# A change to a kernel

A Trainium2 kernel in Tile for eight cores. Each change is traced through the code before it is run; then its result is given, and at the end why.

## The inputs

From the reference program:

~~~python
kernel_name = 'mk_adj_preln_d2_adj_512_5e125e'
~~~

The reference program's inputs, by name, type and shape, before any split over the cores:

~~~text
x: bfloat16 [128, 128, 512]
adj: bfloat16 [128, 128, 128]
L0_gnn_W1: bfloat16 [1024, 512]
L0_gnn_b1: bfloat16 [1024]
L0_gnn_gamma: bfloat16 [1024]
L0_gnn_beta: bfloat16 [1024]
L0_gnn_W2: bfloat16 [512, 1024]
L0_gnn_b2: bfloat16 [512]
L1_gnn_W: bfloat16 [512, 1024]
~~~

## The kernel

This version passes the check below.

~~~python
from contextlib import ExitStack
import concourse.bass as bass
from concourse import mybir
from concourse.libnrt import get_dma_mask_from_physical, logical_to_physical_core_id
from concourse.masks import make_identity
BF = mybir.dt.bfloat16
F32 = mybir.dt.float32
ALU = mybir.AluOpType
ACTF = mybir.ActivationFunctionType
AX = mybir.AxisListType
ENG = mybir.EngineType
P = 128
NB = 16
NP = NB // 2
D = 512
DH = 1024
KD = D // P
KH = DH // P
NARMS = 256
ND = 12
def input_shard_spec():
    return {
        "x": (("core_a", "core_b", "hbm"), None, None),
        "adj": (("core_a", "core_b", "hbm"), None, None),
    }
def kernel(tc, ins, outs):
    with ExitStack() as es:
        _kernel(tc, ins, outs, es)
def _kernel(tc, ins, outs, es):
    nc = tc.nc
    x, adj = ins["x"], ins["adj"]
    W1, b1 = ins["L0_gnn_W1"], ins["L0_gnn_b1"]
    gamma, beta = ins["L0_gnn_gamma"], ins["L0_gnn_beta"]
    W2, b2, W = ins["L0_gnn_W2"], ins["L0_gnn_b2"], ins["L1_gnn_W"]
    out = outs[0]
    def pool(name, bufs, space=None):
        kw = {} if space is None else {"space": space}
        return es.enter_context(tc.tile_pool(name=name, bufs=bufs, **kw))
    PS = bass.MemoryType.PSUM
    const = pool("const", 1)
    landp = pool("land", 1)
    dramp = pool("landd", 1, bass.MemoryType.DRAM)
    sp_ = pool("setup", 1)
    gp = pool("gp", 2)
    bp = pool("bp", 3)
    sm = pool("small", 4)
    pab = pool("pab", 2, PS)
    pc = pool("pc", 1, PS)
    pst = pool("pst", 1, PS)
    pye = pool("pye", 2, PS)
    pd = pool("pd", 2, PS)
    land_s = landp.tile([P, NB - ND, 7, D], BF, name="land_s")
    land_d = dramp.tile([ND, 7, P, D], BF, name="land_d")
    bw2_d = dramp.tile([KD, P], F32, name="bw2_d")
    chunks = [(0, 2), (2, 2), (4, 4), (8, 8)]
    chunk_of = {b: ci for ci, (s, n) in enumerate(chunks) for b in range(s, s + n)}
    xs, adjs, wbs = [], [], []
    for ci, (s, n) in enumerate(chunks):
        xs.append(sp_.tile([P, n, D], BF, name=f"x{ci}"))
        adjs.append(sp_.tile([P, n, P], BF, name=f"adj{ci}"))
        wbs.append(sp_.tile([P, n, P], BF, name=f"wb{ci}"))
    def load_adj(ci, eng):
        s, n = chunks[ci]
        eng.dma_start(out=adjs[ci][:], in_=adj[s:s + n, :, :].rearrange("n c e -> c n e"))
    def load_wb(ci, eng):
        s, n = chunks[ci]
        eng.dma_start(out=wbs[ci][:], in_=adj[s:s + n, 0, :].partition_broadcast(P))
    def load_x(ci, eng):
        s, n = chunks[ci]
        eng.dma_start(out=xs[ci][:], in_=x[s:s + n, :, :].rearrange("n c d -> c n d"))
    w1t = const.tile([P, KD, DH], BF, name="w1t")
    w2t = const.tile([P, KH, D], BF, name="w2t")
    wt = const.tile([P, KH, D], BF, name="wt")
    vec = const.tile([24, P], BF, name="vec")
    b2b = const.tile([P, D], BF, name="b2b")
    load_adj(0, nc.sync)
    load_wb(0, nc.scalar)
    load_x(0, nc.sync)
    nc.sync.dma_start_transpose(out=w1t[:], in_=W1[:, :])
    nc.scalar.dma_start(out=vec[0:8, :], in_=b1[:].rearrange("(k p) -> k p", p=P))
    nc.scalar.dma_start(out=vec[8:16, :], in_=gamma[:].rearrange("(k p) -> k p", p=P))
    nc.scalar.dma_start(out=vec[16:24, :], in_=beta[:].rearrange("(k p) -> k p", p=P))
    load_adj(1, nc.sync)
    load_wb(1, nc.sync)
    load_x(1, nc.sync)
    nc.sync.dma_start_transpose(out=w2t[:], in_=W2[:, :])
    nc.sync.dma_start(out=b2b[:], in_=b2[:].partition_broadcast(P))
    ident = const.tile([P, P], BF, name="ident")
    make_identity(nc, ident[:])
    eps = const.tile([P, 1], F32, name="eps")
    nc.vector.memset(eps[:], 1e-5)
    ones = const.tile([P, P], BF, name="ones")
    nc.vector.memset(ones[:], 1.0)
    vcol = const.tile([P, 24], F32, name="vcol")
    gcol = const.tile([P, KH], F32, name="gcol")
    bcol = const.tile([P, KH], BF, name="bcol")
    gb = const.tile([P, KH, P], BF, name="gb")
    w2c = const.tile([P, KH, D], BF, name="w2c")
    wmean = const.tile([P, D], F32, name="wmean")
    bw2c = const.tile([P, KD], F32, name="bw2c")
    bw2 = const.tile([P, D], F32, name="bw2")
    def prep_vec():
        vps = pd.tile([P, 24], BF, tag="d", name="vps")
        nc.tensor.transpose(vps[:], vec[:], ident[0:24, 0:24])
        nc.vector.tensor_copy(vcol[:], vps[:])
        nc.vector.tensor_scalar(out=gcol[:], in0=vcol[:, 8:16], scalar1=1.0 / DH, scalar2=None, op0=ALU.mult)
        nc.vector.tensor_copy(bcol[:], vcol[:, 16:24])
        for k in range(KH):
            nc.gpsimd.tensor_scalar(out=gb[:, k, :], in0=ones[:], scalar1=gcol[:, k:k + 1], scalar2=None, op0=ALU.mult)
    def prep_w2():
        mps = pc.tile([P, D], F32, tag="c", name="mps")
        for k in range(KH):
            nc.tensor.matmul(mps[:], lhsT=gb[:, k, :], rhs=w2t[:, k, :], start=(k == 0), stop=(k == KH - 1))
        nc.scalar.copy(wmean[:], mps[:])
        bps = pst.tile([P, KD], F32, tag="s", name="bps")
        for o in range(KD):
            for k in range(KH):
                nc.tensor.matmul(bps[:, o:o + 1], lhsT=w2t[:, k, o * P:(o + 1) * P], rhs=bcol[:, k:k + 1],
                                 start=(k == 0), stop=(k == KH - 1))
        nc.scalar.copy(bw2c[:], bps[:])
        nc.scalar.dma_start(out=bw2_d[:, :].rearrange("o p -> p o"), in_=bw2c[:])
        nc.scalar.dma_start(out=bw2[:], in_=bw2_d[:, :].rearrange("o p -> (o p)").partition_broadcast(P))
        for k in range(KH):
            nc.vector.scalar_tensor_tensor(out=w2c[:, k, :], in0=w2t[:, k, :], scalar=vcol[:, 8 + k:9 + k], in1=wmean[:],
                                           op0=ALU.mult, op1=ALU.subtract)
    st = {}
    def setup(ci):
        s, n = chunks[ci]
        at, wb = adjs[ci], wbs[ci]
        fast = ci == 0
        e2 = nc.vector if ci < 2 else nc.gpsimd
        T = lambda nm, dt=BF: sp_.tile([P, n, P], dt, name=f"{nm}{ci}")
        H = T("H")
        nc.vector.tensor_scalar(out=H[:], in0=at[:], scalar1=0.0, scalar2=None, op0=ALU.not_equal)
        Hw = T("Hw")
        e2.tensor_tensor(out=Hw[:], in0=H[:], in1=wb[:], op=ALU.mult)
        dn = sp_.tile([P, 2 * n], F32, name=f"dn{ci}")
        nc.vector.tensor_reduce(out=dn[:, 0:n], in_=Hw[:], axis=AX.X, op=ALU.add)
        nc.vector.tensor_reduce(out=dn[:, n:], in_=at[:], axis=AX.X, op=ALU.add)
        dpos = sp_.tile([P, n], F32, name=f"dpos{ci}")
        nc.vector.tensor_scalar(out=dpos[:], in0=dn[:, 0:n], scalar1=0.0, scalar2=None, op0=ALU.is_gt)
        nc.vector.tensor_scalar(out=dn[:, 0:n], in0=dn[:, 0:n], scalar1=1e-30, scalar2=None, op0=ALU.max)
        nc.vector.tensor_scalar(out=dn[:, n:], in0=dn[:, n:], scalar1=1e-6, scalar2=None, op0=ALU.max)
        nc.vector.reciprocal(dn[:], dn[:])
        nc.vector.tensor_tensor(out=dn[:, 0:n], in0=dn[:, 0:n], in1=dpos[:], op=ALU.mult)
        HD, an = T("HD"), T("an")
        for b in range(n):
            e2.tensor_scalar(out=HD[:, b, :], in0=H[:, b, :], scalar1=dn[:, b:b + 1], scalar2=None, op0=ALU.mult)
        for b in range(n):
            e2.tensor_scalar(out=an[:, b, :], in0=at[:, b, :], scalar1=dn[:, n + b:n + b + 1], scalar2=None, op0=ALU.mult)
        HT, HDT = T("HT"), T("HDT")
        IA = sp_.tile([P, 2, n, P], BF, name=f"IA{ci}")
        for b in range(n):
            nc.gpsimd.tensor_copy(IA[:, 0, b, :], ident[:])
        if fast:
            hps = pd.tile([P, 3, n, P], BF, tag="d", name="hps")
            for b in range(n):
                nc.tensor.transpose(hps[:, 0, b, :], H[:, b, :], ident[:])
            for b in range(n):
                nc.tensor.transpose(hps[:, 1, b, :], HD[:, b, :], ident[:])
            for b in range(n):
                nc.tensor.transpose(hps[:, 2, b, :], an[:, b, :], ident[:])
            nc.scalar.copy(HT[:], hps[:, 0, :, :])
            nc.scalar.copy(IA[:, 1, :, :], hps[:, 2, :, :])
            hdt_src = lambda b: hps[:, 1, b, :]
        else:
            nc.sync.dma_start_transpose(out=HT[:], in_=H[:].rearrange("p n e -> p (n e)"))
            hd_t = T("hdt")
            nc.sync.dma_start_transpose(out=hd_t[:], in_=HD[:].rearrange("p n e -> p (n e)"))
            nc.sync.dma_start_transpose(out=IA[:, 1, :, :], in_=an[:].rearrange("p n e -> p (n e)"))
            hdt_src = lambda b: hd_t[:, b, :]
        be = sp_.tile([P, n], F32, name=f"be{ci}")
        nc.vector.tensor_reduce(out=be[:], in_=HT[:], axis=AX.X, op=ALU.add)
        bpos = sp_.tile([P, n], F32, name=f"bpos{ci}")
        nc.vector.tensor_scalar(out=bpos[:], in0=be[:], scalar1=0.0, scalar2=None, op0=ALU.is_gt)
        nc.vector.tensor_scalar(out=be[:], in0=be[:], scalar1=1.0, scalar2=None, op0=ALU.max)
        nc.vector.reciprocal(be[:], be[:])
        nc.vector.tensor_tensor(out=be[:], in0=be[:], in1=bpos[:], op=ALU.mult)
        for b in range(n):
            (nc.vector if fast else e2).tensor_scalar(out=HDT[:, b, :], in0=hdt_src(b), scalar1=be[:, b:b + 1], scalar2=None, op0=ALU.mult)
        st["c", ci] = (HT, HDT, IA)
    def ln_small(mv, n, tag):
        sd = sm.tile([P, n], F32, tag=f"sd{tag}", name="sd")
        nc.scalar.activation(sd[:], mv[:, :, 1], ACTF.Sqrt, bias=eps[:])
        rs = sm.tile([P, n], F32, tag=f"rs{tag}", name="rs")
        nc.vector.reciprocal(rs[:], sd[:])
        nm = sm.tile([P, n], F32, tag=f"nm{tag}", name="nm")
        nc.vector.scalar_tensor_tensor(out=nm[:], in0=mv[:, :, 0], scalar=-1.0, in1=rs[:], op0=ALU.mult, op1=ALU.mult)
        return rs, nm
    def ln1(p):
        ci = chunk_of[2 * p]
        o = 2 * p - chunks[ci][0]
        xt = xs[ci]
        mv = sm.tile([P, 2, 2], F32, tag="mv1", name="mv1")
        for b in range(2):
            bs = sm.tile([P, 6], F32, tag="bs1", name="bs1")
            nc.vector.bn_stats(out=bs[:], in_=xt[:, o + b, :])
            nc.vector.bn_aggr(out=mv[:, b, :], in_=bs[:])
        rs, nm = ln_small(mv, 2, "a")
        h = gp.tile([P, 2, D], BF, tag="h", name="h")
        for b in range(2):
            nc.scalar.activation(h[:, b, :], xt[:, o + b, :], ACTF.Relu, bias=nm[:, b:b + 1], scale=rs[:, b:b + 1])
        t = gp.tile([P, 2, D], BF, tag="t", name="t", bufs=3)
        for b in range(2):
            nc.gpsimd.tensor_tensor(out=t[:, b, :], in0=xt[:, o + b, :], in1=b2b[:], op=ALU.add)
            nc.gpsimd.tensor_tensor(out=t[:, b, :], in0=t[:, b, :], in1=h[:, b, :], op=ALU.add)
        st["h", p], st["t", p] = h, t
    def stage_a(p):
        ci = chunk_of[2 * p]
        o = 2 * p - chunks[ci][0]
        HT, HDT, _ = st["c", ci]
        h = st["h", p]
        aps = pab.tile([P, 2, P], F32, tag="ab", name="aps")
        for b in range(2):
            nc.tensor.matmul(aps[:, b, :], lhsT=HT[:, o + b, :], rhs=HDT[:, o + b, :], start=True, stop=True)
        AT = gp.tile([P, 2, P], BF, tag="AT", name="AT", bufs=3)
        nc.scalar.copy(AT[:], aps[:])
        st["AT", p] = AT
        aht = gp.tile([P, KD, 2 * P], BF, tag="aht", name="aht")
        for k2 in range(KD // 2):
            ps = pab.tile([P, 2, 2, P], F32, tag="ab", name="psa")
            for kk in range(2):
                k = 2 * k2 + kk
                for b in range(2):
                    nc.tensor.matmul(ps[:, kk, b, :], lhsT=h[:, b, k * P:(k + 1) * P], rhs=AT[:, b, :], start=True, stop=True)
            (nc.scalar.copy if k2 else nc.vector.tensor_copy)(aht[:, 2 * k2:2 * k2 + 2, :], ps[:].rearrange("p k b c -> p k (b c)"))
        st["aht", p] = aht
    def stage_b(p, half):
        aht = st["aht", p]
        if half == 0:
            st["r", p] = gp.tile([P, 2, KH, 2 * P], BF, tag="r", name="r")
        r = st["r", p]
        for m2 in range(half * KH // 4, (half + 1) * KH // 4):
            ps = pab.tile([P, 2, 2 * P], F32, tag="ab", name="psb")
            for mm in range(2):
                m = 2 * m2 + mm
                for k in range(KD):
                    nc.tensor.matmul(ps[:, mm, :], lhsT=w1t[:, k, m * P:(m + 1) * P], rhs=aht[:, k, :], start=(k == 0), stop=(k == KD - 1))
            for mm in range(2):
                m = 2 * m2 + mm
                nc.scalar.activation(r[:, 0, m, :], ps[:, mm, :], ACTF.Relu, bias=vcol[:, m:m + 1])
        if half == 1:
            nc.vector.tensor_tensor(out=r[:, 1, :, :], in0=r[:, 0, :, :], in1=r[:, 0, :, :], op=ALU.mult)
            t4 = gp.tile([P, 2, 4, 2 * P], BF, tag="t4", name="t4", bufs=1)
            nc.vector.tensor_tensor(out=t4[:], in0=r[:, :, 0:4, :], in1=r[:, :, 4:8, :], op=ALU.add)
            t2 = gp.tile([P, 2, 2, 2 * P], BF, tag="t2", name="t2", bufs=1)
            nc.vector.tensor_tensor(out=t2[:], in0=t4[:, :, 0:2, :], in1=t4[:, :, 2:4, :], op=ALU.add)
            t1 = gp.tile([P, 2, 2 * P], BF, tag="t1", name="t1")
            nc.vector.tensor_tensor(out=t1[:], in0=t2[:, :, 0, :], in1=t2[:, :, 1, :], op=ALU.add)
            st["t1", p] = t1
    def stats(p):
        t1 = st["t1", p]
        sps = pst.tile([P, 2, 2], F32, tag="s", name="sps")
        for j in range(2):
            for b in range(2):
                nc.tensor.matmul(sps[:, j, b:b + 1], lhsT=t1[:, j, b * P:(b + 1) * P], rhs=ones[:, 0:1], start=True, stop=True)
        m = sm.tile([P, 2, 2], F32, tag="m", name="m")
        nc.vector.tensor_scalar(out=m[:], in0=sps[:], scalar1=1.0 / DH, scalar2=None, op0=ALU.mult)
        v = sm.tile([P, 2], F32, tag="v", name="v")
        nc.vector.tensor_tensor(out=v[:], in0=m[:, 0, :], in1=m[:, 0, :], op=ALU.mult)
        nc.vector.tensor_tensor(out=v[:], in0=m[:, 1, :], in1=v[:], op=ALU.subtract)
        nc.vector.tensor_scalar(out=v[:], in0=v[:], scalar1=0.0, scalar2=None, op0=ALU.max)
        sd = sm.tile([P, 2], F32, tag="sdc", name="sdc")
        nc.scalar.activation(sd[:], v[:], ACTF.Sqrt, bias=eps[:])
        rs = sm.tile([P, 2], F32, tag="rsc", name="rsc")
        nc.vector.reciprocal(rs[:], sd[:])
        st["rs", p] = rs
    def stage_c(i):
        p, b = divmod(i, 2)
        r = st["r", p]
        cps = pc.tile([P, D], F32, tag="c", name="cps")
        for k in range(KH):
            nc.tensor.matmul(cps[:], lhsT=r[:, 0, k, b * P:(b + 1) * P], rhs=w2c[:, k, :], start=(k == 0), stop=(k == KH - 1))
        if b == 0:
            stats(p)
        rs = st["rs", p]
        xw = bp.tile([P, D], BF, tag="xw", name="xw")
        nc.vector.scalar_tensor_tensor(out=xw[:], in0=cps[:], scalar=rs[:, b:b + 1], in1=bw2[:], op0=ALU.mult, op1=ALU.add)
        st["xw", i] = xw
    def stage_y(i):
        p, b = divmod(i, 2)
        AT, t, xw = st["AT", p], st["t", p], st["xw", i]
        yps = pye.tile([P, D], F32, tag="ye", name="yps")
        nc.tensor.matmul(yps[:], lhsT=AT[:, b, :], rhs=xw[:], start=True, stop=True)
        x1 = bp.tile([P, D], F32, tag="x1", name="x1")
        nc.vector.tensor_tensor(out=x1[:], in0=yps[:], in1=t[:, b, :], op=ALU.add)
        bs = sm.tile([P, 6], F32, tag="bs2", name="bs2")
        nc.vector.bn_stats(out=bs[:], in_=x1[:])
        mv = sm.tile([P, 1, 2], F32, tag="mv2", name="mv2")
        nc.vector.bn_aggr(out=mv[:, 0, :], in_=bs[:])
        rs, nm = ln_small(mv, 1, "b")
        h2 = bp.tile([P, D], BF, tag="h2", name="h2")
        nc.scalar.activation(h2[:], x1[:], ACTF.Relu, bias=nm[:], scale=rs[:])
        st["x1", i], st["h2", i] = x1, h2
    def stage_d(i):
        ci = chunk_of[i]
        o = i - chunks[ci][0]
        IA = st["c", ci][2]
        h2 = st["h2", i]
        cat = bp.tile([P, KD, 2, P], BF, tag="cat", name="cat")
        for k2 in range(KD // 2):
            dps = pd.tile([P, 2, 2, P], F32, tag="d", name="dps")
            for kk in range(2):
                k = 2 * k2 + kk
                nc.tensor.matmul(dps[:, kk, :, :], lhsT=h2[:, k * P:(k + 1) * P], rhs=IA[:, :, o, :], start=True, stop=True)
            nc.scalar.copy(cat[:, 2 * k2:2 * k2 + 2, :, :], dps[:])
        st["cat", i] = cat
    def stage_e(i, cc):
        cat, x1 = st["cat", i], st["x1", i]
        ops = pye.tile([P, D], F32, tag="ye", name="ops")
        j = 0
        for k in range(KD):
            for half in range(2):
                nc.tensor.matmul(ops[:], lhsT=cat[:, k, half, :], rhs=wt[:, half * KD + k, :], start=(j == 0), stop=(j == KH - 1))
                j += 1
        ob = bp.tile([P, D], BF, tag="ob", name="ob")
        nc.vector.scalar_tensor_tensor(out=ob[:], in0=ops[:], scalar=0.0, in1=x1[:], op0=ALU.max, op1=ALU.add)
        send(i, ob, cc)
    out_r = out[:, :, :].rearrange("(r n) c d -> n r c d", r=8)
    def send(n, ob, cc):
        for arm in tc.SwitchCoreId([ENG.Pool, ENG.SP], n=NARMS):
            lg = arm.logical
            rank = lg % 8
            phys = lambda r: logical_to_physical_core_id(lg - rank + r, arm.node_id_4, trn_type="TRN2")
            root = phys(0)
            if rank == 0:
                if n == 0:
                    cc.wait_entry_barrier(synchronizes=[])
                total = sum(bin(get_dma_mask_from_physical(phys(r), root)).count("1") for r in range(1, 8))
                nc.sync.dma_start(out=out[n, :, :], in_=ob[:])
                if n < ND:
                    src, dst = land_d[n, :, :, :], out_r[n, 1:8, :, :]
                else:
                    src, dst = land_s[:, n - ND, :, :], out_r[n, 1:8, :, :].rearrange("r c d -> c r d")
                cc.wait_inc(cc.sems[n], total, acquire=[src])
                nc.sync.dma_start(out=dst, in_=src)
            else:
                dst = land_d[n, rank - 1, :, :] if n < ND else land_s[:, n - ND, rank - 1, :]
                cc.remote_dma(dst, ob[:], remote_sem=cc.sems[n], pid=root % 8, routing_id=arm.pa.rid,
                              dma_engine_mask=get_dma_mask_from_physical(phys(rank), root))
    with tc.manual_schedule(engines={ENG.PE}):
        setup(0)
        ln1(0)
        prep_vec()
        stage_a(0)
        stage_b(0, 0)
        stage_b(0, 1)
        setup(1)
        ln1(1)
        prep_w2()
        load_adj(2, nc.sync)
        load_wb(2, nc.sync)
        load_adj(3, nc.sync)
        load_wb(3, nc.sync)
        load_x(2, nc.sync)
        nc.sync.dma_start_transpose(out=wt[:], in_=W[:, :])
        load_x(3, nc.sync)
        setup(2)
        setup(3)
        cc = None
        for i in range(NB + 1):
            p, b = divmod(i, 2)
            more = p + 1 < NP
            if i < NB:
                if b == 0 and more:
                    stage_a(p + 1)
                stage_c(i)
            if i >= 1:
                stage_d(i - 1)
            if i < NB:
                if more:
                    stage_b(p + 1, b)
                stage_y(i)
                if b == 0 and p + 2 < NP:
                    ln1(p + 2)
            if i >= 1:
                if cc is None:
                    cc = es.enter_context(tc.collective(replica_groups=[list(range(8))], shared_outs=[land_d[:], land_s[:]], sems=NB))
                stage_e(i - 1, cc)
~~~

## The check

Each version is built for the chip and then run in the instruction-level simulator with its race detector on. The run must end, and the outputs must be finite and agree with the reference within bounds. A version can fail by a data race, a semaphore race, a deadlock, NaN or inf, wrong values, a read of memory that it has not written, or a refusal by the build. The simulator fills memory that was never written with NaN and refuses most reads of bytes that still belong to an earlier tile. Tile gives a tile its slot at its first write; tiles of one tag take their slots in the order in which the code first writes them, while other ready work may be reordered; a deadlock over slots is found when the kernel is built.

## Change 1, to the kernel above

~~~diff
--- before.py
+++ after.py
@@ -17,7 +17,7 @@
 KD = D // P
 KH = DH // P
 NARMS = 256
-ND = 12
+ND = 13
 def input_shard_spec():
     return {
         "x": (("core_a", "core_b", "hbm"), None, None),
@@ -41,8 +41,8 @@
     landp = pool("land", 1)
     dramp = pool("landd", 1, bass.MemoryType.DRAM)
     sp_ = pool("setup", 1)
-    gp = pool("gp", 2)
-    bp = pool("bp", 3)
+    gp = pool("gp", 3)
+    bp = pool("bp", 4)
     sm = pool("small", 4)
     pab = pool("pab", 2, PS)
     pc = pool("pc", 1, PS)
@@ -74,17 +74,17 @@
     vec = const.tile([24, P], BF, name="vec")
     b2b = const.tile([P, D], BF, name="b2b")
     load_adj(0, nc.sync)
-    load_wb(0, nc.scalar)
-    load_x(0, nc.sync)
+    load_x(0, nc.scalar)
+    load_wb(0, nc.sync)
     nc.sync.dma_start_transpose(out=w1t[:], in_=W1[:, :])
-    nc.scalar.dma_start(out=vec[0:8, :], in_=b1[:].rearrange("(k p) -> k p", p=P))
     nc.scalar.dma_start(out=vec[8:16, :], in_=gamma[:].rearrange("(k p) -> k p", p=P))
-    nc.scalar.dma_start(out=vec[16:24, :], in_=beta[:].rearrange("(k p) -> k p", p=P))
+    nc.gpsimd.dma_start(out=vec[0:8, :], in_=b1[:].rearrange("(k p) -> k p", p=P))
+    nc.gpsimd.dma_start(out=vec[16:24, :], in_=beta[:].rearrange("(k p) -> k p", p=P))
+    nc.gpsimd.dma_start(out=b2b[:], in_=b2[:].partition_broadcast(P))
     load_adj(1, nc.sync)
     load_wb(1, nc.sync)
     load_x(1, nc.sync)
     nc.sync.dma_start_transpose(out=w2t[:], in_=W2[:, :])
-    nc.sync.dma_start(out=b2b[:], in_=b2[:].partition_broadcast(P))
     ident = const.tile([P, P], BF, name="ident")
     make_identity(nc, ident[:])
     eps = const.tile([P, 1], F32, name="eps")
@@ -92,7 +92,7 @@
     ones = const.tile([P, P], BF, name="ones")
     nc.vector.memset(ones[:], 1.0)
     vcol = const.tile([P, 24], F32, name="vcol")
-    gcol = const.tile([P, KH], F32, name="gcol")
+    gcol = const.tile([P, KH], BF, name="gcol")
     bcol = const.tile([P, KH], BF, name="bcol")
     gb = const.tile([P, KH, P], BF, name="gb")
     w2c = const.tile([P, KH, D], BF, name="w2c")
@@ -105,8 +105,7 @@
         nc.vector.tensor_copy(vcol[:], vps[:])
         nc.vector.tensor_scalar(out=gcol[:], in0=vcol[:, 8:16], scalar1=1.0 / DH, scalar2=None, op0=ALU.mult)
         nc.vector.tensor_copy(bcol[:], vcol[:, 16:24])
-        for k in range(KH):
-            nc.gpsimd.tensor_scalar(out=gb[:, k, :], in0=ones[:], scalar1=gcol[:, k:k + 1], scalar2=None, op0=ALU.mult)
+        nc.vector.tensor_copy(gb[:], gcol[:].unsqueeze(2).to_broadcast([P, KH, P]))
     def prep_w2():
         mps = pc.tile([P, D], F32, tag="c", name="mps")
         for k in range(KH):
@@ -121,6 +120,11 @@
         nc.scalar.dma_start(out=bw2_d[:, :].rearrange("o p -> p o"), in_=bw2c[:])
         nc.scalar.dma_start(out=bw2[:], in_=bw2_d[:, :].rearrange("o p -> (o p)").partition_broadcast(P))
         for k in range(KH):
+            if k > 4:
+                w2g = gp.tile([P, D], BF, tag="w2g", name="w2g", bufs=2)
+                nc.scalar.activation(w2g[:], w2t[:, k, :], ACTF.Copy, scale=vcol[:, 8 + k:9 + k])
+                nc.gpsimd.tensor_tensor(out=w2c[:, k, :], in0=w2g[:], in1=wmean[:], op=ALU.subtract)
+                continue
             nc.vector.scalar_tensor_tensor(out=w2c[:, k, :], in0=w2t[:, k, :], scalar=vcol[:, 8 + k:9 + k], in1=wmean[:],
                                            op0=ALU.mult, op1=ALU.subtract)
     st = {}
@@ -128,11 +132,11 @@
         s, n = chunks[ci]
         at, wb = adjs[ci], wbs[ci]
         fast = ci == 0
-        e2 = nc.vector if ci < 2 else nc.gpsimd
+        e2 = nc.gpsimd if ci == 3 else nc.vector
         T = lambda nm, dt=BF: sp_.tile([P, n, P], dt, name=f"{nm}{ci}")
         H = T("H")
         nc.vector.tensor_scalar(out=H[:], in0=at[:], scalar1=0.0, scalar2=None, op0=ALU.not_equal)
-        Hw = T("Hw")
+        Hw = HD = wb
         e2.tensor_tensor(out=Hw[:], in0=H[:], in1=wb[:], op=ALU.mult)
         dn = sp_.tile([P, 2 * n], F32, name=f"dn{ci}")
         nc.vector.tensor_reduce(out=dn[:, 0:n], in_=Hw[:], axis=AX.X, op=ALU.add)
@@ -143,17 +147,22 @@
         nc.vector.tensor_scalar(out=dn[:, n:], in0=dn[:, n:], scalar1=1e-6, scalar2=None, op0=ALU.max)
         nc.vector.reciprocal(dn[:], dn[:])
         nc.vector.tensor_tensor(out=dn[:, 0:n], in0=dn[:, 0:n], in1=dpos[:], op=ALU.mult)
-        HD, an = T("HD"), T("an")
+        an = at
         for b in range(n):
             e2.tensor_scalar(out=HD[:, b, :], in0=H[:, b, :], scalar1=dn[:, b:b + 1], scalar2=None, op0=ALU.mult)
         for b in range(n):
-            e2.tensor_scalar(out=an[:, b, :], in0=at[:, b, :], scalar1=dn[:, n + b:n + b + 1], scalar2=None, op0=ALU.mult)
+            if ci < 2:
+                nc.scalar.activation(an[:, b, :], at[:, b, :], ACTF.Copy, scale=dn[:, n + b:n + b + 1])
+            else:
+                nc.gpsimd.tensor_scalar(out=an[:, b, :], in0=at[:, b, :], scalar1=dn[:, n + b:n + b + 1], scalar2=None, op0=ALU.mult)
         HT, HDT = T("HT"), T("HDT")
         IA = sp_.tile([P, 2, n, P], BF, name=f"IA{ci}")
-        for b in range(n):
-            nc.gpsimd.tensor_copy(IA[:, 0, b, :], ident[:])
+        be = sp_.tile([P, n], F32, name=f"be{ci}")
         if fast:
             hps = pd.tile([P, 3, n, P], BF, tag="d", name="hps")
+            beps = pst.tile([P, n], F32, tag="s", name="beps")
+            for b in range(n):
+                nc.tensor.matmul(beps[:, b:b + 1], lhsT=H[:, b, :], rhs=ones[:, 0:1], start=True, stop=True)
             for b in range(n):
                 nc.tensor.transpose(hps[:, 0, b, :], H[:, b, :], ident[:])
             for b in range(n):
@@ -165,12 +174,14 @@
             hdt_src = lambda b: hps[:, 1, b, :]
         else:
             nc.sync.dma_start_transpose(out=HT[:], in_=H[:].rearrange("p n e -> p (n e)"))
-            hd_t = T("hdt")
+            hd_t = HDT
             nc.sync.dma_start_transpose(out=hd_t[:], in_=HD[:].rearrange("p n e -> p (n e)"))
             nc.sync.dma_start_transpose(out=IA[:, 1, :, :], in_=an[:].rearrange("p n e -> p (n e)"))
             hdt_src = lambda b: hd_t[:, b, :]
-        be = sp_.tile([P, n], F32, name=f"be{ci}")
-        nc.vector.tensor_reduce(out=be[:], in_=HT[:], axis=AX.X, op=ALU.add)
+        if fast:
+            nc.vector.tensor_copy(be[:], beps[:])
+        else:
+            nc.vector.tensor_reduce(out=be[:], in_=HT[:], axis=AX.X, op=ALU.add)
         bpos = sp_.tile([P, n], F32, name=f"bpos{ci}")
         nc.vector.tensor_scalar(out=bpos[:], in0=be[:], scalar1=0.0, scalar2=None, op0=ALU.is_gt)
         nc.vector.tensor_scalar(out=be[:], in0=be[:], scalar1=1.0, scalar2=None, op0=ALU.max)
@@ -178,6 +189,8 @@
         nc.vector.tensor_tensor(out=be[:], in0=be[:], in1=bpos[:], op=ALU.mult)
         for b in range(n):
             (nc.vector if fast else e2).tensor_scalar(out=HDT[:, b, :], in0=hdt_src(b), scalar1=be[:, b:b + 1], scalar2=None, op0=ALU.mult)
+        for b in range(n):
+            nc.gpsimd.tensor_copy(IA[:, 0, b, :], ident[:])
         st["c", ci] = (HT, HDT, IA)
     def ln_small(mv, n, tag):
         sd = sm.tile([P, n], F32, tag=f"sd{tag}", name="sd")
@@ -200,22 +213,23 @@
         h = gp.tile([P, 2, D], BF, tag="h", name="h")
         for b in range(2):
             nc.scalar.activation(h[:, b, :], xt[:, o + b, :], ACTF.Relu, bias=nm[:, b:b + 1], scale=rs[:, b:b + 1])
-        t = gp.tile([P, 2, D], BF, tag="t", name="t", bufs=3)
+        t = gp.tile([P, 2, D], BF, tag="t", name="t", bufs=5)
         for b in range(2):
             nc.gpsimd.tensor_tensor(out=t[:, b, :], in0=xt[:, o + b, :], in1=b2b[:], op=ALU.add)
             nc.gpsimd.tensor_tensor(out=t[:, b, :], in0=t[:, b, :], in1=h[:, b, :], op=ALU.add)
         st["h", p], st["t", p] = h, t
-    def stage_a(p):
+    def stage_g(p):
         ci = chunk_of[2 * p]
         o = 2 * p - chunks[ci][0]
         HT, HDT, _ = st["c", ci]
-        h = st["h", p]
-        aps = pab.tile([P, 2, P], F32, tag="ab", name="aps")
+        aps = pst.tile([P, 2, P], F32, tag="s", name="aps")
         for b in range(2):
             nc.tensor.matmul(aps[:, b, :], lhsT=HT[:, o + b, :], rhs=HDT[:, o + b, :], start=True, stop=True)
-        AT = gp.tile([P, 2, P], BF, tag="AT", name="AT", bufs=3)
+        AT = gp.tile([P, 2, P], BF, tag="AT", name="AT", bufs=5)
         nc.scalar.copy(AT[:], aps[:])
         st["AT", p] = AT
+    def stage_a(p):
+        h, AT = st["h", p], st["AT", p]
         aht = gp.tile([P, KD, 2 * P], BF, tag="aht", name="aht")
         for k2 in range(KD // 2):
             ps = pab.tile([P, 2, 2, P], F32, tag="ab", name="psa")
@@ -239,14 +253,18 @@
             for mm in range(2):
                 m = 2 * m2 + mm
                 nc.scalar.activation(r[:, 0, m, :], ps[:, mm, :], ACTF.Relu, bias=vcol[:, m:m + 1])
+    def tree(p, half):
+        r = st["r", p]
+        s0, s1, s2 = half * 4, half * 4 + 2, half * 4 + 4
+        nc.vector.tensor_tensor(out=r[:, 1, s0:s2, :], in0=r[:, 0, s0:s2, :], in1=r[:, 0, s0:s2, :], op=ALU.mult)
+        t2 = gp.tile([P, 2, 2, 2 * P], BF, tag="t2", name="t2", bufs=2)
+        nc.vector.tensor_tensor(out=t2[:], in0=r[:, :, s0:s1, :], in1=r[:, :, s1:s2, :], op=ALU.add)
+        th = gp.tile([P, 2, 2 * P], BF, tag=f"th{half}", name="th", bufs=2)
+        nc.vector.tensor_tensor(out=th[:], in0=t2[:, :, 0, :], in1=t2[:, :, 1, :], op=ALU.add)
+        st["th", p, half] = th
         if half == 1:
-            nc.vector.tensor_tensor(out=r[:, 1, :, :], in0=r[:, 0, :, :], in1=r[:, 0, :, :], op=ALU.mult)
-            t4 = gp.tile([P, 2, 4, 2 * P], BF, tag="t4", name="t4", bufs=1)
-            nc.vector.tensor_tensor(out=t4[:], in0=r[:, :, 0:4, :], in1=r[:, :, 4:8, :], op=ALU.add)
-            t2 = gp.tile([P, 2, 2, 2 * P], BF, tag="t2", name="t2", bufs=1)
-            nc.vector.tensor_tensor(out=t2[:], in0=t4[:, :, 0:2, :], in1=t4[:, :, 2:4, :], op=ALU.add)
-            t1 = gp.tile([P, 2, 2 * P], BF, tag="t1", name="t1")
-            nc.vector.tensor_tensor(out=t1[:], in0=t2[:, :, 0, :], in1=t2[:, :, 1, :], op=ALU.add)
+            t1 = gp.tile([P, 2, 2 * P], BF, tag="t1", name="t1", bufs=2)
+            (nc.gpsimd if p else nc.vector).tensor_tensor(out=t1[:], in0=st["th", p, 0][:], in1=th[:], op=ALU.add)
             st["t1", p] = t1
     def stats(p):
         t1 = st["t1", p]
@@ -271,8 +289,6 @@
         cps = pc.tile([P, D], F32, tag="c", name="cps")
         for k in range(KH):
             nc.tensor.matmul(cps[:], lhsT=r[:, 0, k, b * P:(b + 1) * P], rhs=w2c[:, k, :], start=(k == 0), stop=(k == KH - 1))
-        if b == 0:
-            stats(p)
         rs = st["rs", p]
         xw = bp.tile([P, D], BF, tag="xw", name="xw")
         nc.vector.scalar_tensor_tensor(out=xw[:], in0=cps[:], scalar=rs[:, b:b + 1], in1=bw2[:], op0=ALU.mult, op1=ALU.add)
@@ -305,7 +321,7 @@
                 nc.tensor.matmul(dps[:, kk, :, :], lhsT=h2[:, k * P:(k + 1) * P], rhs=IA[:, :, o, :], start=True, stop=True)
             nc.scalar.copy(cat[:, 2 * k2:2 * k2 + 2, :, :], dps[:])
         st["cat", i] = cat
-    def stage_e(i, cc):
+    def stage_e(i):
         cat, x1 = st["cat", i], st["x1", i]
         ops = pye.tile([P, D], F32, tag="ye", name="ops")
         j = 0
@@ -313,9 +329,9 @@
             for half in range(2):
                 nc.tensor.matmul(ops[:], lhsT=cat[:, k, half, :], rhs=wt[:, half * KD + k, :], start=(j == 0), stop=(j == KH - 1))
                 j += 1
-        ob = bp.tile([P, D], BF, tag="ob", name="ob")
+        ob = bp.tile([P, D], BF, tag="ob", name="ob", bufs=10)
         nc.vector.scalar_tensor_tensor(out=ob[:], in0=ops[:], scalar=0.0, in1=x1[:], op0=ALU.max, op1=ALU.add)
-        send(i, ob, cc)
+        send(i, ob, coll["cc"])
     out_r = out[:, :, :].rearrange("(r n) c d -> n r c d", r=8)
     def send(n, ob, cc):
         for arm in tc.SwitchCoreId([ENG.Pool, ENG.SP], n=NARMS):
@@ -338,42 +354,76 @@
                 dst = land_d[n, rank - 1, :, :] if n < ND else land_s[:, n - ND, rank - 1, :]
                 cc.remote_dma(dst, ob[:], remote_sem=cc.sems[n], pid=root % 8, routing_id=arm.pa.rid,
                               dma_engine_mask=get_dma_mask_from_physical(phys(rank), root))
+    coll = {}
+    def open_cc():
+        coll["cc"] = es.enter_context(tc.collective(replica_groups=[list(range(8))], shared_outs=[land_d[:], land_s[:]], sems=NB))
     with tc.manual_schedule(engines={ENG.PE}):
         setup(0)
         ln1(0)
         prep_vec()
+        stage_g(0)
         stage_a(0)
+        setup(1)
+        ln1(1)
+        load_adj(2, nc.sync)
+        load_wb(2, nc.sync)
+        load_x(2, nc.sync)
         stage_b(0, 0)
         stage_b(0, 1)
-        setup(1)
-        ln1(1)
+        tree(0, 0)
         prep_w2()
-        load_adj(2, nc.sync)
-        load_wb(2, nc.sync)
+        stage_g(1)
+        stage_a(1)
+        tree(0, 1)
+        stage_b(1, 0)
+        stats(0)
+        stage_b(1, 1)
+        setup(2)
+        ln1(2)
+        nc.sync.dma_start_transpose(out=wt[:], in_=W[:, :])
         load_adj(3, nc.sync)
         load_wb(3, nc.sync)
-        load_x(2, nc.sync)
-        nc.sync.dma_start_transpose(out=wt[:], in_=W[:, :])
         load_x(3, nc.sync)
-        setup(2)
-        setup(3)
-        cc = None
-        for i in range(NB + 1):
+        for i in range(NB):
             p, b = divmod(i, 2)
-            more = p + 1 < NP
-            if i < NB:
-                if b == 0 and more:
-                    stage_a(p + 1)
+            q = p + 2
+            if i == 0:
+                stage_g(2)
+                stage_c(0)
+                stage_a(2)
+            else:
+                if b == 0 and q < NP:
+                    stage_a(q)
                 stage_c(i)
+            if b == 1:
+                if q + 1 < NP:
+                    stage_g(q + 1)
+                if p + 1 < NP:
+                    stats(p + 1)
+            if i >= 2:
+                stage_e(i - 2)
+            elif q < NP:
+                stage_b(q, b)
+            stage_y(i)
+            if i == 0:
+                tree(1, 0)
+                tree(1, 1)
+            elif i == 1:
+                tree(2, 0)
+                tree(2, 1)
+            elif b == 1 and q < NP:
+                tree(q, 0)
+            elif b == 0 and p > 1 and q - 1 < NP:
+                tree(q - 1, 1)
             if i >= 1:
                 stage_d(i - 1)
-            if i < NB:
-                if more:
-                    stage_b(p + 1, b)
-                stage_y(i)
-                if b == 0 and p + 2 < NP:
-                    ln1(p + 2)
-            if i >= 1:
-                if cc is None:
-                    cc = es.enter_context(tc.collective(replica_groups=[list(range(8))], shared_outs=[land_d[:], land_s[:]], sems=NB))
-                stage_e(i - 1, cc)
+            if i >= 2 and q < NP:
+                stage_b(q, b)
+            if b == 0 and q + 1 < NP:
+                ln1(q + 1)
+            if i == 0:
+                setup(3)
+                open_cc()
+        stage_e(NB - 2)
+        stage_d(NB - 1)
+        stage_e(NB - 1)
~~~

### Trace

1. Inventory, in diff order.
   - `ND` goes 12 to 13: `land_d` is [13,7,P,D], `land_s` is [P,3,7,D].
   - `gp` goes 2 to 3, `bp` 3 to 4.
   - Loads of chunk 0, `vec` and `b2b` change queues.
   - `gcol` becomes bf16; `gb` comes from one broadcast copy.
   - `w2c` for k=5,6,7 goes through `w2g` on ScalarE and GpSimd.
   - `setup`: `Hw`, `HD` alias `wb`; `an` aliases `at`; `hd_t` aliases `HDT`; `beps` in tag "s"; the identity copy moves last.
   - `t` and `AT` get 5 slots; `aps` moves to tag "s" in `stage_g`.
   - `tree` has tags t2, th0, th1, t1 with 2 slots each.
   - `stats` leaves `stage_c`; `ob` gets 10 slots; the collective opens at i=0; the main loop is re-pipelined.

2. Landing buffers. For n=0..12 the code uses `land_d[n]`. For n=13,14,15 it uses `land_s[:, n - ND]` = 0,1,2 of 3. Sender and root both test `n < ND`, and `shared_outs` names both. Each n has its own bytes and its own `cc.sems[n]`, so no landing region is reused.

3. SBUF bytes per partition.
   - `land_s` 3*7*512*2 = 21504.
   - const: w1t, w2t, wt, w2c 4*8192 = 32768; gb, wmean, bw2 6144; b2b 1024; vec, ident, ones 768; small ones 224; total 40928.
   - setup, 16 batches: x 16384, adj 4096, wb 4096, H 4096, HT 4096, HDT 4096, IA 8192 = 45056, plus about 600.
   - gp: h 6144, t 10240, AT 2560, aht 6144, r 24576, t2 4096, th 4096, t1 2048, w2g 2048 = 61952.
   - bp: xw 4096, x1 8192, h2 4096, cat 8192, ob 10240 = 34816.
   - small: about 1700.

   The sum is about 206550. The Trainium skill's SBUF page gives about 208 KiB usable, 212992. The margin is about 6.3 KiB, so it fits.

4. PSUM banks: pab 2, pc 1, pst 1, pye 2, pd 2 = 8. `hps` is 3*2*128*2 = 1536 B, `aps` 1024 B, `beps` 8 B; each fits one bank.

5. Loads. `vec` rows 0:8, 8:16 and 16:24 are disjoint and all precede `nc.tensor.transpose(vps[:], vec[:], ...)`. `b2b` is written before `ln1(0)`. Tile tracks these tiles whatever the queue. The transposing DMAs all stay on `nc.sync`, one stream.

6. `gb`. `gcol[:].unsqueeze(2).to_broadcast([P, KH, P])` yields [P,8,128], matching `gb`. The value rounds to bf16 once, as the former product with 1.0 did. Source and destination are SBUF on VectorE.

7. `w2c`, k=5..7. `w2g` has 2 slots and 3 tiles: k=7 takes k=5's slot after the GpSimd subtract. That subtract depends only on `w2g` and `wmean`, and `wmean` is written by `nc.scalar.copy(wmean[:], mps[:])` before. GpSimd touches only SBUF. The extra bf16 rounding is the size of the output's own rounding. The per-partition `scale` on a Copy is an ordinary ScalarE pointer scale.

8. Do the aliases destroy a value still needed? `Hw` overwrites `wb` element for element; its only later reader is the reduce into `dn[:, 0:n]`. `HD` then overwrites it using `H` and `dn`, which itself depends on that reduce. `at` is read by `H` and by the reduce into `dn[:, n:]`, and the scaling needs that `dn`. In the slow path the DMA writes `HDT`, and the scale by `be` rewrites each element in place after it. The transposes of `HD` and `an` follow their writers by tile dependence. No old value is read late.

9. `beps`. With `lhsT=H[:, b, :]` and `rhs=ones[:, 0:1]`, out[e] = sum over c of H[c,e], the row sum of HT. `ones` is memset before `setup(0)`. Column 1's `start=True` clears status bits, not data, as the skill's PSUM page says, so column 0 keeps its finished value.

10. Tag "s", one slot. Order: beps, aps(0), bps, aps(1), sps(0), aps(2), aps(3), sps(1), then aps and sps alternately. Each tile is evacuated by VectorE or ScalarE into an available small or AT tile. PE order equals this order. sps(0) needs t1(0), from `tree(0, 1)`, written earlier in the code; nothing it needs lies later on PE.

11. Do names exist before their reads?
   - i=0: `stage_g(2)` uses chunk 2, set up; `stage_c(0)` uses rs(0); `stage_a(2)` uses h(2) from `ln1(2)`; `stage_b(2,0)`; trees of pair 1; `ln1(3)`; `setup(3)`; collective.
   - i=1: `stage_g(3)` (chunk 2); `stats(1)` reads t1(1) from i=0; `stage_b(2,1)` in the `elif`; trees of 2.
   - i=2: `stage_a(3)` has AT(3), h(3); `stage_e(0)` has cat(0) from i=1; `stage_b(3,0)` at the end; `ln1(4)` after `load_x(3)`.
   - i=3: `stage_g(4)` needs chunk 3, ready; `stats(2)`; `tree(3,0)` reads only r columns 0:4 from i=2.
   - i=4: `tree(3,1)` follows `stage_b(3,1)` of i=3.
   - Last: `stage_b(7,·)` at 10 and 11, `tree(7,0)` at 11, `tree(7,1)` at 12, `stats(7)` at 13, `stage_c(14)` next.
   - Tail: e(14), d(15), e(15); d(14) ran at i=15.

   Each pair gets one of each stage.

12. Slot lifetimes. r(3) is first written at the end of i=2; r(0) is last read by `stage_c(1)`. AT(5) comes at i=5, AT(0) ends at y(1). t(5) comes at i=4, t(0) also ends at y(1). x1(4) comes at y(4), x1(0) ends at e(0) in i=2. cat(4) comes at i=5, cat(0) ends at i=2. th0(p+2) and t1(p+2) follow their readers: t1(2) at i=1 is after stats(0). rs has 4 slots. In "ye", e(i-2) precedes y(i), each evacuated by VectorE. Could a slot request wait on a later PE instruction? None found.

13. Communication. `open_cc()` follows the traced transposes of `setup(3)` and `wt`, and none is traced later. `stage_e(0)` at i=2 finds `coll["cc"]` set, and n==0 is still the first send, holding the root's entry barrier. After the entry barrier, non-root cores do not wait for output slots from the root's compute; `ob` waits for its own send. The inside of the collective is not printed.

14. Weighing. No fault is established. The riskiest new accesses are the in-place aliases on `wb` and `at`, closed by the `dn` dependence through `nc.vector.reciprocal(dn[:], dn[:])`, and the single "s" slot, closed by its prompt evacuations. What remains is the 6.3 KiB space margin. The forecast is that the version passes.

Verdict before the run: it passes the check (chance of passing: 86 in 100).

### Result

The version passed the check.

## Why change 1 passed

A near version read memory that it had not written, or went out of bounds:

~~~text
concourse.bass_interp.WorkerFailure: Worker process crashed during simulation: 1 (exit code 1), 2 (exit code 1), 3 (exit code 1), 4 (exit code 1), 5 (exit code 1), 6 (exit code 1), 7 (exit code 1), 8 (exit code 1)
Worker 1 raised RuntimeError: Attempt to read data for sbuf tensor b2b_148 (id: 23) accessed memory that's uninitialized
(The other workers' errors are in this exception's `raised`, and on stderr.)
~~~

From that version to this one:

~~~diff
--- before.py
+++ after.py
@@ -81,4 +81,5 @@
     nc.gpsimd.dma_start(out=vec[0:8, :], in_=b1[:].rearrange("(k p) -> k p", p=P))
     nc.gpsimd.dma_start(out=vec[16:24, :], in_=beta[:].rearrange("(k p) -> k p", p=P))
+    nc.gpsimd.dma_start(out=b2b[:], in_=b2[:].partition_broadcast(P))
     load_adj(1, nc.sync)
     load_wb(1, nc.sync)
@@ -365,5 +366,4 @@
         setup(1)
         ln1(1)
-        nc.sync.dma_start(out=b2b[:], in_=b2[:].partition_broadcast(P))
         load_adj(2, nc.sync)
         load_wb(2, nc.sync)
~~~

The place most easily broken is the moved load of `b2b`. Change 1 takes it off `nc.sync` and issues `nc.gpsimd.dma_start(out=b2b[:], in_=b2[:].partition_broadcast(P))` beside the `vec` loads, still above `setup(0)` and `ln1(0)`. The reader is in `ln1`: `nc.gpsimd.tensor_tensor(out=t[:, b, :], in0=xt[:, o + b, :], in1=b2b[:], op=ALU.add)`. Since the write comes earlier in the code, Tile records a read-after-write dependence and makes the add wait for the DMA, whichever queue issues it.

The near version has no such early line. Its only write of `b2b` stands after `ln1(1)`, so the adds of `ln1(0)` and `ln1(1)` come before any write. Tile draws dependences from the accesses in code order, so those reads have nothing to wait for, and the late DMA can only be ordered behind them. The message names `b2b_148` as uninitialized. It does not name the reading instruction; likely it is the first add of `ln1(0)`. The deciding rule is the check's ban on reading unwritten memory, together with that code order. The two differing hunks move exactly this write.

The trace in hindsight. Step 5 decided it: "`b2b` is written before `ln1(0)`" is the fact whose absence broke the near version, though step 14 ranks other accesses as riskier.

Step 10 is false in one place: "then aps and sps alternately". `stage_g` stops at pair 7, so after aps(7) and sps(5) come sps(6) and sps(7) back to back; each is still evacuated into `m` first.

The byte sums of step 3 recount correctly, about 206550 against 212992. The pass settles that margin for the build, the single "s" slot and the aliases on `wb` and `at`. Step 13 partly rested on the unprinted inside of the collective; the simulator accepted it, the chip was not run.

To carry over. When a change moves the load of a constant between queues or stages, find the first helper call that reads that tile, and check that the load is traced above it, since Tile orders a read only behind writes already traced.
